# Synchronisation between the tensor and vector engines in the expert loop of the second feed-forward layer

A Trainium2 kernel in raw Bass, reviewed for correctness before it was run.

## The reference

~~~python
import numpy as np
import jax
import jax.numpy as jnp
def _softmax(x, axis=-1):
    return jax.nn.softmax(x, axis=axis)
def _gelu(x):
    return jax.nn.gelu(x, approximate=True)
def _silu(x):
    return jax.nn.silu(x)
def _sigmoid(x):
    return jax.nn.sigmoid(x)
def _layernorm(x, axis=-1, eps=1e-05):
    m = jnp.mean(x, axis=axis, keepdims=True)
    v = jnp.var(x, axis=axis, keepdims=True)
    return (x - m) / jnp.sqrt(v + eps)
def _scatter_add(tgt, idx, src, axis=0):
    return tgt.at[idx].add(src)
def _segment_sum(src, seg, n):
    return jax.ops.segment_sum(src, seg, n)
kernel_name = 'mk_flamingo_gated_d2_seqx_r8_975eb1'
def setup_inputs(seed: int=0):
    np.random.seed(seed)
    _w = jnp.asarray
    def _rec_inputs():
        import jax
        import jax.numpy as jnp
        _rk = jax.random.key(seed)
        x = -0.0002928 + 1 * jax.random.normal(jax.random.fold_in(_rk, 1), (8, 128, 128), jnp.float32)
        _lenS = 128 - jax.random.randint(jax.random.fold_in(_rk, 7), (8,), 0, max(1, 128 // 4) + 1, jnp.int32)
        _lenS2 = 128 - jax.random.randint(jax.random.fold_in(_rk, 8), (8,), 0, max(1, 128 // 4) + 1, jnp.int32)
        _ctx_1024P = jax.random.normal(jax.random.fold_in(_rk, 11), (8, 16, 128), jnp.float32)
        _ctx_1024c = jax.random.dirichlet(jax.random.fold_in(_rk, 511), 0.3 * jnp.ones((16,), jnp.float32), (8, 128))
        _ctx_1024t = jnp.einsum('bsk,bkd->bsd', _ctx_1024c, _ctx_1024P)
        _ctx_1024t = _ctx_1024t * jax.lax.rsqrt(jnp.mean(jnp.square(_ctx_1024t)) + 1e-12) * 0.953939
        ctx_1024 = -1.39393e-06 + 0.999914 * (_ctx_1024t + 0.3 * jax.random.normal(jax.random.fold_in(_rk, 611), (8, 128, 128), jnp.float32))
        _g = jax.random.normal(jax.random.fold_in(_rk, 9001), (2, 2), jnp.float32)
        _g = jnp.sign(_g) * jnp.maximum(jnp.abs(_g), 1.0) + (_g == 0) * 1.0
        g_xattn = _g[0]
        g_ffn = _g[1]
        return (x, ctx_1024, g_xattn, g_ffn)
    x, ctx_1024, g_xattn, g_ffn = _rec_inputs()
    def _L0_xattn_setup():
        import jax, jax.numpy as jnp
        import numpy as np
        D_MODEL = 128
        N_HEADS = 16
        D_K = D_MODEL // N_HEADS
        LOCAL_WINDOW = 128
        GLOBAL_TOKENS = 16
        def sparse_mask(seq_len):
            i = jnp.arange(seq_len)[:, None]
            j = jnp.arange(seq_len)[None, :]
            local = jnp.abs(i - j) <= LOCAL_WINDOW
            glob = (i < GLOBAL_TOKENS) | (j < GLOBAL_TOKENS)
            causal = j <= i
            return ((local | glob) & causal)[None, None]
        key = jax.random.key(seed)
        ks = jax.random.split(key, 11)
        B, S = (2, 256)
        std = 1.0 / np.sqrt(D_MODEL)
        inp = {'query': jax.random.normal(ks[0], (B, S, D_MODEL), jnp.float32), 'key': jax.random.normal(ks[1], (B, S, D_MODEL), jnp.float32), 'value': jax.random.normal(ks[2], (B, S, D_MODEL), jnp.float32), 'w_q': jax.random.normal(ks[3], (D_MODEL, D_MODEL), jnp.float32) * std, 'b_q': jnp.zeros((D_MODEL,), jnp.float32), 'w_k': jax.random.normal(ks[4], (D_MODEL, D_MODEL), jnp.float32) * std, 'b_k': jnp.zeros((D_MODEL,), jnp.float32), 'w_v': jax.random.normal(ks[5], (D_MODEL, D_MODEL), jnp.float32) * std, 'b_v': jnp.zeros((D_MODEL,), jnp.float32), 'w_o': jax.random.normal(ks[6], (D_MODEL, D_MODEL), jnp.float32) * std, 'b_o': jnp.zeros((D_MODEL,), jnp.float32)}
        return inp
    _L0_xattn_all = _L0_xattn_setup()
    _L0_xattn_in = {k: v for k, v in _L0_xattn_all.items() if k in ('w_q', 'b_q', 'w_k', 'b_k', 'w_v', 'b_v', 'w_o', 'b_o')}
    del _L0_xattn_all
    def _L0_ffn_setup():
        import jax, jax.numpy as jnp
        import numpy as np
        HIDDEN = 128
        INNER = 512
        def _weight_quant(w):
            scale = 1.0 / jnp.clip(jnp.mean(jnp.abs(w)), 1e-05)
            wq = jnp.clip(jnp.round(w * scale), -1.0, 1.0) / scale
            return w + jax.lax.stop_gradient(wq - w)
        def _act_quant(x):
            scale = 127.0 / jnp.clip(jnp.max(jnp.abs(x), axis=-1, keepdims=True), 1e-05)
            xq = jnp.clip(jnp.round(x * scale), -128.0, 127.0) / scale
            return x + jax.lax.stop_gradient(xq - x)
        def _bitlinear(x, w):
            return jnp.einsum('bsi,oi->bso', _act_quant(x), _weight_quant(w))
        key = jax.random.key(seed)
        k0, k1, k2, k3 = jax.random.split(key, 4)
        x = jax.random.normal(k0, (4, 256, HIDDEN), dtype=jnp.float32)
        w_gate = jax.random.normal(k1, (INNER, HIDDEN), dtype=jnp.float32) / np.sqrt(HIDDEN)
        w_up = jax.random.normal(k2, (INNER, HIDDEN), dtype=jnp.float32) / np.sqrt(HIDDEN)
        w_down = jax.random.normal(k3, (HIDDEN, INNER), dtype=jnp.float32) / np.sqrt(INNER)
        return {'x': x, 'w_gate': w_gate, 'w_up': w_up, 'w_down': w_down}
    _L0_ffn_all = _L0_ffn_setup()
    _L0_ffn_in = {k: v for k, v in _L0_ffn_all.items() if k in ('w_gate', 'w_up', 'w_down')}
    del _L0_ffn_all
    def _L1_xattn_setup():
        import jax, jax.numpy as jnp
        import numpy as np
        E = 128
        H = 16
        D = E // H
        key = jax.random.key(seed)
        ks = jax.random.split(key, 12)
        B, Tq, Tk = (2, 128, 1024)
        s = 0.02
        return {'hidden_states': jax.random.normal(ks[0], (B, Tq, E), jnp.float32), 'key_value_states': jax.random.normal(ks[1], (B, Tk, E), jnp.float32), 'Wq': jax.random.normal(ks[2], (E, E), jnp.float32) * s, 'bq': jnp.zeros((E,), jnp.float32), 'Wk': jax.random.normal(ks[3], (E, E), jnp.float32) * s, 'bk': jnp.zeros((E,), jnp.float32), 'Wv': jax.random.normal(ks[4], (E, E), jnp.float32) * s, 'bv': jnp.zeros((E,), jnp.float32), 'Wo': jax.random.normal(ks[5], (E, E), jnp.float32) * s, 'bo': jnp.zeros((E,), jnp.float32), 'stride': 16}
    _L1_xattn_all = _L1_xattn_setup()
    _L1_xattn_in = {k: v for k, v in _L1_xattn_all.items() if k in ('Wq', 'bq', 'Wk', 'bk', 'Wv', 'bv', 'Wo', 'bo')}
    del _L1_xattn_all
    def _L1_ffn_setup():
        import jax, jax.numpy as jnp
        import numpy as np
        DIM = 128
        MOE_HID = 64
        SHARED_HID = 256
        N_EXPERTS = 16
        TOP_K = 2
        NORM_TOPK_PROB = True
        key = jax.random.key(seed)
        ks = jax.random.split(key, 9)
        s = 0.02
        x = jax.random.normal(ks[0], (2, 128, DIM), dtype=jnp.float32)
        Wg = jax.random.normal(ks[1], (N_EXPERTS, DIM), dtype=jnp.float32) * s
        We_gate = jax.random.normal(ks[2], (N_EXPERTS, MOE_HID, DIM), dtype=jnp.float32) * s
        We_up = jax.random.normal(ks[3], (N_EXPERTS, MOE_HID, DIM), dtype=jnp.float32) * s
        We_down = jax.random.normal(ks[4], (N_EXPERTS, DIM, MOE_HID), dtype=jnp.float32) * s
        Ws_gate = jax.random.normal(ks[5], (SHARED_HID, DIM), dtype=jnp.float32) * s
        Ws_up = jax.random.normal(ks[6], (SHARED_HID, DIM), dtype=jnp.float32) * s
        Ws_down = jax.random.normal(ks[7], (DIM, SHARED_HID), dtype=jnp.float32) * s
        Wsg = jax.random.normal(ks[8], (1, DIM), dtype=jnp.float32) * s
        return {'x': x, 'Wg': Wg, 'We_gate': We_gate, 'We_up': We_up, 'We_down': We_down, 'Ws_gate': Ws_gate, 'Ws_up': Ws_up, 'Ws_down': Ws_down, 'Wsg': Wsg}
    _L1_ffn_all = _L1_ffn_setup()
    _L1_ffn_in = {k: v for k, v in _L1_ffn_all.items() if k in ('Wg', 'We_gate', 'We_up', 'We_down', 'Ws_gate', 'Ws_up', 'Ws_down', 'Wsg')}
    del _L1_ffn_all
    return {'x': x, 'ctx_1024': ctx_1024, 'g_xattn': g_xattn, 'g_ffn': g_ffn, 'L0_xattn_w_q': _L0_xattn_in['w_q'], 'L0_xattn_b_q': _L0_xattn_in['b_q'], 'L0_xattn_w_k': _L0_xattn_in['w_k'], 'L0_xattn_b_k': _L0_xattn_in['b_k'], 'L0_xattn_w_v': _L0_xattn_in['w_v'], 'L0_xattn_b_v': _L0_xattn_in['b_v'], 'L0_xattn_w_o': _L0_xattn_in['w_o'], 'L0_xattn_b_o': _L0_xattn_in['b_o'], 'L0_ffn_w_gate': _L0_ffn_in['w_gate'], 'L0_ffn_w_up': _L0_ffn_in['w_up'], 'L0_ffn_w_down': _L0_ffn_in['w_down'], 'L1_xattn_Wq': _L1_xattn_in['Wq'], 'L1_xattn_bq': _L1_xattn_in['bq'], 'L1_xattn_Wk': _L1_xattn_in['Wk'], 'L1_xattn_bk': _L1_xattn_in['bk'], 'L1_xattn_Wv': _L1_xattn_in['Wv'], 'L1_xattn_bv': _L1_xattn_in['bv'], 'L1_xattn_Wo': _L1_xattn_in['Wo'], 'L1_xattn_bo': _L1_xattn_in['bo'], 'L1_ffn_Wg': _L1_ffn_in['Wg'], 'L1_ffn_We_gate': _L1_ffn_in['We_gate'], 'L1_ffn_We_up': _L1_ffn_in['We_up'], 'L1_ffn_We_down': _L1_ffn_in['We_down'], 'L1_ffn_Ws_gate': _L1_ffn_in['Ws_gate'], 'L1_ffn_Ws_up': _L1_ffn_in['Ws_up'], 'L1_ffn_Ws_down': _L1_ffn_in['Ws_down'], 'L1_ffn_Wsg': _L1_ffn_in['Wsg']}
def reference(x, ctx_1024, g_xattn, g_ffn, L0_xattn_w_q, L0_xattn_b_q, L0_xattn_w_k, L0_xattn_b_k, L0_xattn_w_v, L0_xattn_b_v, L0_xattn_w_o, L0_xattn_b_o, L0_ffn_w_gate, L0_ffn_w_up, L0_ffn_w_down, L1_xattn_Wq, L1_xattn_bq, L1_xattn_Wk, L1_xattn_bk, L1_xattn_Wv, L1_xattn_bv, L1_xattn_Wo, L1_xattn_bo, L1_ffn_Wg, L1_ffn_We_gate, L1_ffn_We_up, L1_ffn_We_down, L1_ffn_Ws_gate, L1_ffn_Ws_up, L1_ffn_Ws_down, L1_ffn_Wsg):
    import jax
    import jax.numpy as jnp
    def _L0_xattn_ref(query, key, value, w_q, b_q, w_k, b_k, w_v, b_v, w_o, b_o):
        import jax, jax.numpy as jnp
        import numpy as np
        D_MODEL = 128
        N_HEADS = 16
        D_K = D_MODEL // N_HEADS
        LOCAL_WINDOW = 128
        GLOBAL_TOKENS = 16
        def sparse_mask(seq_len):
            i = jnp.arange(seq_len)[:, None]
            j = jnp.arange(seq_len)[None, :]
            local = jnp.abs(i - j) <= LOCAL_WINDOW
            glob = (i < GLOBAL_TOKENS) | (j < GLOBAL_TOKENS)
            causal = j <= i
            return ((local | glob) & causal)[None, None]
        B, S, _ = query.shape
        def proj(x, w, b):
            y = x @ w.T + b
            return y.reshape(B, S, N_HEADS, D_K).transpose(0, 2, 1, 3)
        q = proj(query, w_q, b_q)
        k = proj(key, w_k, b_k)
        v = proj(value, w_v, b_v)
        scores = jnp.einsum('bhqd,bhkd->bhqk', q, k) / np.sqrt(D_K).astype(np.float32)
        mask = sparse_mask(S)
        scores = jnp.where(mask, scores, -jnp.inf)
        attn = jax.nn.softmax(scores, axis=-1)
        out = jnp.einsum('bhqk,bhkd->bhqd', attn, v)
        out = out.transpose(0, 2, 1, 3).reshape(B, S, D_MODEL)
        return out @ w_o.T + b_o
    def _L0_ffn_ref(x, w_gate, w_up, w_down):
        import jax, jax.numpy as jnp
        import numpy as np
        HIDDEN = 128
        INNER = 512
        def _weight_quant(w):
            scale = 1.0 / jnp.clip(jnp.mean(jnp.abs(w)), 1e-05)
            wq = jnp.clip(jnp.round(w * scale), -1.0, 1.0) / scale
            return w + jax.lax.stop_gradient(wq - w)
        def _act_quant(x):
            scale = 127.0 / jnp.clip(jnp.max(jnp.abs(x), axis=-1, keepdims=True), 1e-05)
            xq = jnp.clip(jnp.round(x * scale), -128.0, 127.0) / scale
            return x + jax.lax.stop_gradient(xq - x)
        def _bitlinear(x, w):
            return jnp.einsum('bsi,oi->bso', _act_quant(x), _weight_quant(w))
        gate = jax.nn.silu(_bitlinear(x, w_gate))
        up = _bitlinear(x, w_up)
        return _bitlinear(gate * up, w_down)
    def _L1_xattn_ref(hidden_states, key_value_states, Wq, bq, Wk, bk, Wv, bv, Wo, bo, stride):
        import jax, jax.numpy as jnp
        import numpy as np
        E = 128
        H = 16
        D = E // H
        B, Tq, _ = hidden_states.shape
        Tk = key_value_states.shape[1]
        scaling = D ** (-0.5)
        Q = (hidden_states @ Wq.T + bq).reshape(B, Tq, H, D).transpose(0, 2, 1, 3)
        K = (key_value_states @ Wk.T + bk).reshape(B, Tk, H, D).transpose(0, 2, 1, 3)
        V = (key_value_states @ Wv.T + bv).reshape(B, Tk, H, D).transpose(0, 2, 1, 3)
        m = Tk // stride
        idx = jnp.arange(H)[:, None] + stride * jnp.arange(m)[None, :]
        gather = idx[None, :, :, None]
        Kg = jnp.take_along_axis(K, gather, axis=2)
        Vg = jnp.take_along_axis(V, gather, axis=2)
        scores = jnp.einsum('bhqd,bhkd->bhqk', Q, Kg) * scaling
        attn = jax.nn.softmax(scores, axis=-1)
        out = jnp.einsum('bhqk,bhkd->bhqd', attn, Vg)
        out = out.transpose(0, 2, 1, 3).reshape(B, Tq, E)
        return out @ Wo.T + bo
    def _L1_ffn_ref(x, Wg, We_gate, We_up, We_down, Ws_gate, Ws_up, Ws_down, Wsg):
        import jax, jax.numpy as jnp
        import numpy as np
        DIM = 128
        MOE_HID = 64
        SHARED_HID = 256
        N_EXPERTS = 16
        TOP_K = 2
        NORM_TOPK_PROB = True
        B, S, D = x.shape
        xt = x.reshape(-1, D)
        gates = jax.nn.softmax(xt @ Wg.T, axis=-1)
        scores, inds = jax.lax.top_k(gates, TOP_K)
        if NORM_TOPK_PROB:
            scores = scores / jnp.sum(scores, axis=-1, keepdims=True)
        g = jnp.einsum('td,ehd->teh', xt, We_gate)
        u = jnp.einsum('td,ehd->teh', xt, We_up)
        h = jax.nn.silu(g) * u
        y_all = jnp.einsum('teh,edh->ted', h, We_down)
        y_sel = jnp.take_along_axis(y_all, inds[:, :, None], axis=1)
        y = jnp.sum(y_sel * scores[:, :, None], axis=1)
        shared = jax.nn.silu(xt @ Ws_gate.T) * (xt @ Ws_up.T) @ Ws_down.T
        y = y + jax.nn.sigmoid(xt @ Wsg.T) * shared
        return y.reshape(B, S, D)
    x = x + jnp.tanh(g_xattn[0]) * _L0_xattn_ref(_layernorm(x, axis=-1), ctx_1024, ctx_1024, L0_xattn_w_q, L0_xattn_b_q, L0_xattn_w_k, L0_xattn_b_k, L0_xattn_w_v, L0_xattn_b_v, L0_xattn_w_o, L0_xattn_b_o)
    x = x + jnp.tanh(g_ffn[0]) * _L0_ffn_ref(_layernorm(x, axis=-1), L0_ffn_w_gate, L0_ffn_w_up, L0_ffn_w_down)
    x = x + jnp.tanh(g_xattn[1]) * _L1_xattn_ref(_layernorm(x, axis=-1), ctx_1024, L1_xattn_Wq, L1_xattn_bq, L1_xattn_Wk, L1_xattn_bk, L1_xattn_Wv, L1_xattn_bv, L1_xattn_Wo, L1_xattn_bo, 16)
    x = x + jnp.tanh(g_ffn[1]) * _L1_ffn_ref(_layernorm(x, axis=-1), L1_ffn_Wg, L1_ffn_We_gate, L1_ffn_We_up, L1_ffn_We_down, L1_ffn_Ws_gate, L1_ffn_Ws_up, L1_ffn_Ws_down, L1_ffn_Wsg)
    return x
_drawn_inputs = setup_inputs
def setup_inputs(seed=0):
    import zlib
    import numpy as np
    out = dict(_drawn_inputs(seed))
    spreads = {'g_ffn': (-1.0, 0.6),
     'L0_xattn_b_q': (0.0, 0.431),
     'L0_xattn_b_k': (0.0, 0.8),
     'L0_xattn_b_v': (0.0, 0.1),
     'L0_xattn_b_o': (0.0, 0.1),
     'L1_xattn_bq': (0.0, 0.8),
     'L1_xattn_bk': (0.0, 0.8),
     'L1_xattn_bv': (0.0, 0.42),
     'L1_xattn_bo': (0.0, 0.1)}
    factors = {'L1_xattn_Wq': 8.0,
     'L1_xattn_Wk': 8.0,
     'L1_ffn_Wg': 8.0,
     'L1_ffn_We_gate': 8.0,
     'L1_ffn_We_up': 8.0,
     'L1_ffn_We_down': 8.0,
     'L1_ffn_Ws_gate': 8.0,
     'L1_ffn_Ws_up': 8.0,
     'L1_ffn_Ws_down': 8.0,
     'L1_ffn_Wsg': 8.0}
    for name, (base, spread) in spreads.items():
        noise = np.random.default_rng([zlib.crc32(name.encode()), seed]).standard_normal(out[name].shape)
        drawn = base * np.exp(spread * noise) if base else spread * noise
        out[name] = jnp.asarray(drawn.astype(out[name].dtype))
    for name, factor in factors.items():
        out[name] = (out[name] * factor).astype(out[name].dtype)
    return out
~~~

## The kernel before

This version failed with a data race:

~~~text
PsumBankConflict: PSUM bank conflict (core 0): DVE READ(bank4) and the earlier PE WRITE(bank4) both use PSUM bank 4, partitions 0-31, and nothing orders them: the earlier instruction is PE instruction #698 and engine DVE is only synchronized with PE instructions through #697. Two engines may not access one 2048-byte PSUM bank within the same 32-partition quadrant at the same time, reads included and whether or not their bytes overlap (here partitions 0-127 on PE and 0-127 on DVE): the bank is one single-ported RAM per partition and the hardware does not arbitrate. On trn2 the NEFF runs to completion and NRT reports TRAINIUM_NC_ERROR_TYPE_PSUM_COLLISION (NRT_EXEC_COMPLETED_WITH_ERR, code 1004), a colliding read can return corrupted data and a colliding Activation or DVE write is mostly dropped; measured for every pairing of a PE write, an Activation read or write and a DVE read or write in one block, clean across quadrants and across banks. Order the two with a semaphore wait, or put them on different banks. (neuron-cc's scheduler fences such pairs, in a pass concourse does not run; Tile serializes the accesses to each PSUM bank.)
Prior Instruction I-2008 :  PE Matmult out=[dt.float32@bank4_set:[[512, 128], [1, 512]]] in=[dt.bfloat16@wT_set:[[1024, 51], [1, 512]], dt.bfloat16@sels_set:[[1280, 51], [1, 128]]] start_tensor_calc=True stop_tensor_calc=True tile_size=(64, 128) tile_position=(0, 0)  update:S[e_Gp]++1
[cut]
~~~

Parts that the change does not touch are left out, as marked.

~~~python
from contextlib import ExitStack
import numpy as np
import concourse.bass as bass
from concourse import mybir
F32 = mybir.dt.float32
BF16 = mybir.dt.bfloat16
ALU = mybir.AluOpType
ACT = mybir.ActivationFunctionType
AX = mybir.AxisListType
B, S, D = 8, 128, 128
H, DK = 16, 8
NG, NQ = 4, 4
QW = 32
VW = DK + 1
INNER = 512
KEYS = 8
HALF = 4
NE, HID, SHARED = 16, 64, 256
NR = NE + 1
NC = (NE * HID + SHARED) // 128
SCALE = float(DK) ** -0.5
EPS = 1e-5
QMIN = 1e-5
MAGIC = 1.5 * 2.0 ** 23
MASKED = -1e30
A_WQ, A_WK, A_WV, A_WO, A_ID = 0, 512, 1024, 1152, 1280
A_BQ, A_BK, A_BV, A_GX, A_GF = 1408, 1412, 1416, 1417, 1419
A_COLS = 1421
L_WQ, L_WK, L_WV, L_WO, L_MK, L_MV = (128 * k for k in range(6))
L_BQ, L_BK, L_BV = 768, 769, 770
L_COLS = 771
def build(nc, x, ctxT, aw, rows, fw, lw, sel, ew, out):
    es = ExitStack()
    with es:
        def sb(name, shape, dt=F32):
            return es.enter_context(nc.sbuf_tensor(name, shape, dt))
        def sem(name):
            return es.enter_context(nc.semaphore(name))
        bank = [es.enter_context(nc.psum_tensor(f"bank{i}", [128, 512], F32)) for i in range(8)]
# ... lines 40 to 90 left out
        W = HALF * 128
# ... lines 92 to 123 left out
        names = """ld_x ld_c ld_a ld_r ld_f ld_l ld_s ld_e stored ident_ok const_ok gates_ok v_proj v_ok
# ... lines 125 to 129 left out
            n4r t4p t4s lgp lgs r_top r_two r_rest r_chosen r_le r_ex r_exc r_den r_rden r_wt r_split wTp wTs
            e_Gp e_gp e_up e_silr e_tr e_hr e_yp e_res""".split()
        sm = {n: sem(n) for n in names}
        block = es.enter_context(nc.Block())
# ... lines 134 to 284 left out
        def _(dve):
            V = nc.vector
# ... lines 287 to 333 left out
                    dve.wait_ge(sm["a_S"], 4 * n + j + 1)
                    V.tensor_reduce(mx[:, u, j, :], bank[j][:, :].rearrange("p (g k) -> p g k", g=NG), AX.X,
                                    ALU.max).then_inc(sm["a_mx"], 1)
                def sub(j):
                    dve.wait_ge(sm["a_mx"], 4 * n + j + 1)
                    if not first:
                        dve.wait_ge(sm["a_exp"], 4 * n + j - 3)
                    V.tensor_tensor(sx[:, j, :].rearrange("p (g k) -> p g k", g=NG),
                                    bank[j][:, :].rearrange("p (g k) -> p g k", g=NG),
                                    mx[:, u, j, :].unsqueeze(2).to_broadcast([128, NG, S]),
                                    ALU.subtract).then_inc(sm["a_sub"], 1)
                if not last:
                    normalize(xn[:, 1 - u, :], n + 1).then_inc(sm["a_xn"], 1)
                if not first:
                    heads_out(n - 1)
                top(0)
                top(1)
                sub(0)
                if not last:
                    k_copy(n + 1, 1 - u)
                top(2)
                sub(1)
                if not first:
                    residual(n - 1)
                top(3)
                sub(2)
                sub(3)
                if not last:
                    q_copy(n + 1, 1 - u)
            dve.wait_ge(sm["ld_a"], 16)
            k_copy(0, 0)
            q_copy(0, 0)
            dve.wait_ge(sm["gates_ok"], 1)
            attn(0, 0, True, False)
            dve.wait_ge(sm["ld_f"], 16)
            V.tensor_reduce(fabs[:, :], fws[:, :].rearrange("p (m n) -> p m n", m=3), AX.X, ALU.add,
                            apply_absolute_value=True).then_inc(sm["w_abs"], 1)
            dve.wait_ge(sm["w_sum"], 1)
            V.tensor_scalar(fmean[:, :], bank[6][:, 0:3], 1.0 / (INNER * D), None, ALU.mult).then_inc(sm["w_mean"], 1)
            dve.wait_ge(sm["w_mean"], 1)
            V.tensor_scalar(fclip[:, :], fmean[:, :], QMIN, None, ALU.max).then_inc(sm["w_clip"], 1)
            dve.wait_ge(sm["w_clip"], 1)
            V.reciprocal(fscale[:, :], fclip[:, :]).then_inc(sm["w_scale"], 1)
            V.tensor_scalar(fdeq[:, 0:2], fclip[:, 0:2], 1.0 / 127.0, None, ALU.mult).then_inc(sm["w_deq"], 1)
            V.tensor_scalar(fdeq[:, 2:3], fclip[:, 2:3], 1.0 / 127.0, tg[:, 2:3], ALU.mult, ALU.mult)\
                .then_inc(sm["w_deq"], 1)
            with dve.Fori(0, B // 2 - 1) as i:
                attn(2 * i + 1, 1, False, False)
                attn(2 * i + 2, 0, False, False)
            attn(B - 1, 1, False, True)
            heads_out(B - 1)
            dve.wait_ge(sm["ld_l"], 16)
            for s in range(2):
                dve.wait_ge(sm["k3p"], s + 1)
                V.scalar_tensor_tensor(kb[:, s, :].rearrange("p (b t) -> p b t", b=HALF),
                                       bank[s][:, :].rearrange("p (b t) -> p b t", b=HALF), lws[:, L_BK:L_BK + 1],
                                       lws[:, L_MK:L_MK + S].unsqueeze(1).to_broadcast([128, HALF, S]),
                                       ALU.add, ALU.mult).then_inc(sm["k3s"], 1)
                dve.wait_ge(sm["v3p"], s + 1)
                V.tensor_tensor(vb[:, s, :].rearrange("p (b t) -> p b t", b=HALF),
                                bank[2 + s][:, :].rearrange("p (b t) -> p b t", b=HALF),
                                lws[:, L_MV:L_MV + D].unsqueeze(1).to_broadcast([128, HALF, D]),
                                ALU.mult).then_inc(sm["v3s"], 1)
            residual(B - 1)
            aggregate(1)
            def x_quant(n, u):
                at = lambda k: STEPS1 * n + k
                normalize(f_xn[:, :], n).then_inc(sm["f_xstep"], 1)
                dve.wait_ge(sm["f_xstep"], at(1))
                V.tensor_reduce(f_a[:, 0:1], f_xn[:, :], AX.X, ALU.max,
                                apply_absolute_value=True).then_inc(sm["f_xstep"], 1)
                dve.wait_ge(sm["f_xstep"], at(2))
                V.tensor_scalar(f_a[:, 1:2], f_a[:, 0:1], QMIN, None, ALU.max).then_inc(sm["f_xstep"], 1)
                dve.wait_ge(sm["f_xstep"], at(3))
                V.tensor_scalar(f_deq[:, u, :], fdeq[:, 0:2], f_a[:, 1:2], None, ALU.mult).then_inc(sm["f_xstep"], 1)
                V.reciprocal(f_a[:, 2:3], f_a[:, 1:2]).then_inc(sm["f_xstep"], 1)
                dve.wait_ge(sm["f_xstep"], at(5))
                V.tensor_scalar(f_t[:, :], f_xn[:, :], f_a[:, 2:3], 127.0, ALU.mult, ALU.mult).then_inc(sm["f_xstep"], 1)
                dve.wait_ge(sm["f_xstep"], at(6))
                V.tensor_scalar(f_xq[:, u, :], f_t[:, :], MAGIC, MAGIC, ALU.add, ALU.subtract).then_inc(sm["f_xqr"], 1)
            def ffn_residual(n, u):
                dve.wait_ge(sm["f_yp"], n + 1)
                V.scalar_tensor_tensor(tok(x_all, n), bank[6][:, 0:D], f_ah[:, u, 3:4], tok(x_all, n),
                                       ALU.mult, ALU.add).then_inc(sm["f_res"], 1)
                dve.wait_ge(sm["f_res"], n + 1)
                V.bn_stats(tok(stats, n, 6), tok(x_all, n)).then_inc(sm["ln_stats"], 1)
            def ffn(n, u, first, last):
                at = lambda k: STEPS2 * n + k
                if not last:
                    x_quant(n + 1, 1 - u)
                dve.wait_ge(sm["f_up"], n + 1)
                dve.wait_ge(sm["f_silr"], n + 1)
                V.scalar_tensor_tensor(f_h[:, u, :], bank[3 + u][:, :], f_deq[:, u, 1:2], f_sil[:, u, :],
                                       ALU.mult, ALU.mult).then_inc(sm["f_hr"], 1)
                dve.wait_ge(sm["f_hr"], n + 1)
                V.tensor_reduce(f_ah[:, u, 0:1], f_h[:, u, :], AX.X, ALU.max,
                                apply_absolute_value=True).then_inc(sm["f_hstep"], 1)
                dve.wait_ge(sm["f_hstep"], at(1))
                V.tensor_scalar(f_ah[:, u, 1:2], f_ah[:, u, 0:1], QMIN, None, ALU.max).then_inc(sm["f_hstep"], 1)
                dve.wait_ge(sm["f_hstep"], at(2))
                V.reciprocal(f_ah[:, u, 4:5], f_ah[:, u, 1:2]).then_inc(sm["f_hstep"], 1)
                dve.wait_ge(sm["f_hstep"], at(3))
                V.tensor_scalar(f_ah[:, u, 2:3], f_ah[:, u, 4:5], 127.0, None, ALU.mult).then_inc(sm["f_hstep"], 1)
                V.tensor_scalar(f_ah[:, u, 3:4], f_ah[:, u, 1:2], fdeq[:, 2:3], None, ALU.mult).then_inc(sm["f_hstep"], 1)
                if not first:
                    ffn_residual(n - 1, 1 - u)
                dve.wait_ge(sm["f_htr"], n + 1)
                V.tensor_scalar(f_hq[:, u, :], f_ht[:, :], MAGIC, MAGIC, ALU.add, ALU.subtract).then_inc(sm["f_hqr"], 1)
            dve.wait_ge(sm["w_deq"], 2)
            x_quant(0, 0)
            ffn(0, 0, True, False)
            with dve.Fori(0, B // 2 - 1) as i:
                ffn(2 * i + 1, 1, False, False)
                ffn(2 * i + 2, 0, False, False)
            ffn(B - 1, 1, False, True)
            dve.wait_ge(sm["f_hstep"], STEPS2 * B)
            ffn_residual(B - 1, 1)
            aggregate(2)
            for s in range(2):
                for b in range(HALF):
                    last = normalize(n3[:, s, b * D:(b + 1) * D], HALF * s + b)
                last.then_inc(sm["n3r"], 1)
            for s in range(2):
                dve.wait_ge(sm["s3p"], s + 1)
                sc = bank[2 + s][:, :].rearrange("p (b j h) -> p b h j", b=HALF, h=H)
                V.tensor_reduce(m3[:, s, :].rearrange("p (b h) -> p b h", h=H), sc, AX.X, ALU.max).then_inc(sm["m3r"], 1)
            for s in range(2):
                dve.wait_ge(sm["m3r"], s + 1)
                V.tensor_tensor(s3[:, s, :].rearrange("p (b j h) -> p b j h", b=HALF, h=H),
                                bank[2 + s][:, :].rearrange("p (b j h) -> p b j h", b=HALF, h=H),
                                m3[:, s, :].rearrange("p (b h) -> p b h", h=H).unsqueeze(2)
                                .to_broadcast([128, HALF, KEYS, H]), ALU.subtract).then_inc(sm["s3r"], 1)
            for s in range(2):
                dve.wait_ge(sm["p3r"], s + 1)
                V.tensor_reduce(m3[:, s, :].rearrange("p (b h) -> p b h", h=H),
                                p3[:, s, :].rearrange("p (b j h) -> p b h j", b=HALF, h=H), AX.X,
                                ALU.add).then_inc(sm["l3r"], 1)
            for s in range(2):
                dve.wait_ge(sm["l3r"], s + 1)
                V.reciprocal(l3[:, s, :], m3[:, s, :]).then_inc(sm["r3r"], 1)
            for s in range(2):
                dve.wait_ge(sm["o3p"], s + 1)
                dve.wait_ge(sm["r3r"], s + 1)
                V.tensor_tensor(o3[:, s, :].rearrange("p (n e) -> p n e", e=DK),
                                bank[4 + s][:, :].rearrange("p (n e) -> p n e", e=DK),
                                l3[:, s, :].unsqueeze(2).to_broadcast([128, HALF * H, DK]),
                                ALU.mult).then_inc(sm["o3r"], 1)
            for s in range(2):
                dve.wait_ge(sm["y3p"], s + 1)
                xs = x_all[:, s * W:(s + 1) * W]
                V.scalar_tensor_tensor(xs, bank[6 + s][:, :], tg[:, 1:2], xs, ALU.mult, ALU.add).then_inc(sm["x3r"], 1)
            for b in range(B):
                dve.wait_ge(sm["x3r"], b // HALF + 1)
                V.bn_stats(stats[:, 6 * b:6 * b + 6], x_all[:, b * D:(b + 1) * D]).then_inc(sm["ln_stats"], 1)
            aggregate(3)
            for s in range(2):
                for b in range(HALF):
                    last = normalize(n4[:, s, b * D:(b + 1) * D], HALF * s + b)
                last.then_inc(sm["n4r"], 1)
            dve.wait_ge(sm["const_ok"], 4)
            dve.wait_ge(sm["lgs"], 1)
            for b in range(B):
                V.max(top8[:, b, :], lg[:, b, 0:NE]).then_inc(sm["r_top"], 1)
            dve.wait_ge(sm["r_top"], B)
            V.tensor_copy(top2[:, :, 0:2], top8[:, :, 0:2]).then_inc(sm["r_two"], 1)
            V.tensor_tensor(le[:, :, 0:NE], lg[:, :, 0:NE], top8[:, :, 0:1].to_broadcast([128, B, NE]),
                            ALU.subtract).then_inc(sm["r_le"], 1)
            V.tensor_scalar(le[:, :, NE:NR], lg[:, :, NE:NR], -1.0, None, ALU.mult).then_inc(sm["r_le"], 1)
            dve.wait_ge(sm["r_two"], 1)
            for b in range(B):
                V.match_replace(rest[:, b, :], top2[:, b, :], lg[:, b, 0:NE], MASKED).then_inc(sm["r_rest"], 1)
            dve.wait_ge(sm["r_rest"], B)
            V.tensor_tensor(chosen[:, :, :], rest[:, :, :], lg[:, :, 0:NE], ALU.not_equal).then_inc(sm["r_chosen"], 1)
            dve.wait_ge(sm["r_chosen"], 1)
            dve.wait_ge(sm["r_ex"], 1)
            V.tensor_tensor(exc[:, :, 0:NE], ex[:, :, 0:NE], chosen[:, :, :], ALU.mult).then_inc(sm["r_exc"], 1)
            V.tensor_scalar(den[:, :, 1:2], ex[:, :, NE:NR], 1.0, None, ALU.add).then_inc(sm["r_den"], 1)
            V.memset(exc[:, :, NE:NR], 1.0).then_inc(sm["r_exc"], 1)
            dve.wait_ge(sm["r_exc"], 2)
            V.tensor_reduce(den[:, :, 0:1], exc[:, :, 0:NE], AX.X, ALU.add).then_inc(sm["r_den"], 1)
            dve.wait_ge(sm["r_den"], 2)
            V.reciprocal(rden[:, :, :], den[:, :, :]).then_inc(sm["r_rden"], 1)
            dve.wait_ge(sm["r_rden"], 1)
            V.tensor_tensor(wt[:, :, 0:NE], exc[:, :, 0:NE], rden[:, :, 0:1].to_broadcast([128, B, NE]),
                            ALU.mult).then_inc(sm["r_wt"], 1)
            V.tensor_tensor(wt[:, :, NE:NR], exc[:, :, NE:NR], rden[:, :, 1:2], ALU.mult).then_inc(sm["r_wt"], 1)
            dve.wait_ge(sm["r_wt"], 2)
            V.tensor_copy(whi[:, :, 0, :], wt[:, :, :]).then_inc(sm["r_split"], 1)
            dve.wait_ge(sm["r_split"], 1)
            V.tensor_tensor(wr1[:, :, :], wt[:, :, :], whi[:, :, 0, :], ALU.subtract).then_inc(sm["r_split"], 1)
            dve.wait_ge(sm["r_split"], 2)
            V.tensor_copy(whi[:, :, 1, :], wr1[:, :, :]).then_inc(sm["r_split"], 1)
            dve.wait_ge(sm["r_split"], 3)
            V.tensor_tensor(whi[:, :, 2, :], wr1[:, :, :], whi[:, :, 1, :], ALU.subtract).then_inc(sm["r_split"], 1)
            for k in range(2 * NC):
                s, c, u = k // NC, k % NC, k % 2
                dve.wait_ge(sm["e_silr"], k + 1)
                dve.wait_ge(sm["e_up"], k + 1)
                V.tensor_tensor(e_t[:, u, :], e_sil[:, u, :], bank[2 + u][:, :], ALU.mult).then_inc(sm["e_tr"], 1)
                dve.wait_ge(sm["e_tr"], k + 1)
                if k >= 2:
                    dve.wait_ge(sm["e_yp"], k - 1)
                V.tensor_tensor(e_h[:, u, :], e_t[:, u, :], bank[4 + u][:, :], ALU.mult).then_inc(sm["e_hr"], 1)
                if c == NC - 1:
                    dve.wait_ge(sm["e_yp"], k + 1)
                    xs = x_all[:, s * W:(s + 1) * W]
                    V.scalar_tensor_tensor(xs, bank[6 + s][:, :], tg[:, 3:4], xs, ALU.mult, ALU.add)\
                        .then_inc(sm["e_res"], 1)
        @block.tensor
        def _(pe):
            mm = nc.tensor.matmul
            pe.wait_ge(sm["ld_a"], 16)
            pe.wait_ge(sm["ld_c"], 16)
            pe.wait_ge(sm["const_ok"], 4)
            for s in range(2):
                for b in range(HALF):
                    last = mm(bank[4 + s][:, b * D:(b + 1) * D], cT[:, (HALF * s + b) * S:(HALF * s + b + 1) * S],
                              a[:, A_WV:A_WV + D], start=True, stop=True)
                last.then_inc(sm["v_proj"], 1)
            def xT(n, u):
                pe.wait_ge(sm["a_xn"], n + 1)
                nc.tensor.transpose(bank[6][:, 0:S], xn[:, u, :], ident).then_inc(sm["a_xT"], 1)
            def k_proj(n):
                pe.wait_ge(sm["a_xTs"], n + 1)
                for g in range(NG):
                    last = mm(bank[6][:, g * S:(g + 1) * S], a[:, A_WK + 128 * g:A_WK + 128 * (g + 1)], tok(cT, n),
                              start=True, stop=True)
                last.then_inc(sm["a_K"], 1)
            def q_proj(n, u):
                pe.wait_ge(sm["a_ks"], n + 1)
                for g in range(NG):
                    last = mm(bank[6][:, g * S:(g + 1) * S], a[:, A_WQ + 128 * g:A_WQ + 128 * (g + 1)], xnT[:, u, :],
                              start=True, stop=True)
                last.then_inc(sm["a_Q"], 1)
            def oT_heads(n):
                pe.wait_ge(sm["a_on"], n + 1)
                nc.tensor.transpose(bank[7][:, 256:384], on[:, :], ident).then_inc(sm["a_OT"], 1)
            def y_proj(n):
                pe.wait_ge(sm["a_OTs"], n + 1)
                mm(bank[7][:, 384:512], ones_row[:, :], bo[:, 0:D], start=True, stop=False)
                mm(bank[7][:, 384:512], oT[:, :], a[:, A_WO:A_WO + D], start=False, stop=True).then_inc(sm["a_y"], 1)
            def attn(n, u, first, last):
                pe.wait_ge(sm["a_qs"], n + 1)
                if not first:
                    pe.wait_ge(sm["a_sub"], 4 * n)
                for j in range(NQ):
                    mm(bank[j][:, :], identb[:, :], maskb[:, :].unsqueeze(1).to_broadcast([128, NG, S]),
                       start=True, stop=False)
                for g in range(NG):
                    for j in range(NQ):
                        rows = slice(QW * j, QW * (j + 1))
                        ins = mm(bank[j][:, g * S:(g + 1) * S], qT[rows, u, g * S:(g + 1) * S],
                                 kT[rows, u, g * S:(g + 1) * S], start=False, stop=(g == NG - 1))
                        if g == NG - 1:
                            ins.then_inc(sm["a_S"], 1)
                if not last:
                    xT(n + 1, 1 - u)
                if not first:
                    oT_heads(n - 1)
                if not last:
                    k_proj(n + 1)
                if not first:
                    y_proj(n - 1)
                def transposes(j):
                    pe.wait_ge(sm["a_exp"], 4 * n + j + 1)
                    if not first or j >= 2:
                        pe.wait_ge(sm["a_Ts"], 4 * n + j - 1)
                    for g in range(NG):
                        last = nc.tensor.transpose(bank[4 + j % 2][:, g * S:(g + 1) * S],
                                                   pr[:, j, g * S:(g + 1) * S], ident)
                    last.then_inc(sm["a_T"], 1)
                def pv(j):
                    pe.wait_ge(sm["a_Ts"], 4 * n + j + 1)
                    if j == 0 and not first:
                        pe.wait_ge(sm["a_res"], n)
                    for g in range(NG):
                        h = NQ * g + j
                        last = mm(bank[7][:, h * VW:(h + 1) * VW], pT[:, j % 2, g * S:(g + 1) * S],
                                  vaug[:, bass.ds(n * (H * VW) + h * VW, VW)], start=True, stop=True)
                    last.then_inc(sm["a_PV"], 1)
                transposes(0)
                transposes(1)
                pv(0)
                if not last:
                    q_proj(n + 1, 1 - u)
                transposes(2)
                pv(1)
                transposes(3)
                pv(2)
                pv(3)
            pe.wait_ge(sm["ident_ok"], 4)
            xT(0, 0)
            k_proj(0)
            q_proj(0, 0)
            pe.wait_ge(sm["v_ok"], 3)
            pe.wait_ge(sm["ld_r"], 16)
            attn(0, 0, True, False)
            pe.wait_ge(sm["a_qs"], 2)
            pe.wait_ge(sm["w_abs"], 1)
            mm(bank[6][:, 0:3], ones_sq[:, :], fabs[:, :], start=True, stop=True).then_inc(sm["w_sum"], 1)
            pe.wait_ge(sm["w_mean"], 1)
            with pe.Fori(0, B // 2 - 1) as i:
                attn(2 * i + 1, 1, False, False)
                attn(2 * i + 2, 0, False, False)
            attn(B - 1, 1, False, True)
            pe.wait_ge(sm["a_sub"], 4 * B)
            pe.wait_ge(sm["ld_l"], 16)
            for s in range(2):
                mm(bank[s][:, :], lws[:, L_WK:L_WK + D], cT[:, s * W:(s + 1) * W],
                   start=True, stop=True).then_inc(sm["k3p"], 1)
                for b in range(HALF):
                    n = HALF * s + b
                    last = mm(bank[2 + s][:, b * D:(b + 1) * D], cT[:, n * S:(n + 1) * S], lws[:, L_WV:L_WV + D],
                              start=True, stop=True)
                last.then_inc(sm["v3p"], 1)
            oT_heads(B - 1)
            y_proj(B - 1)
            def x_part(n, u, first):
                pe.wait_ge(sm["f_xqr"], n + 1)
                if not first:
                    pe.wait_ge(sm["f_xqTs"], n)
                nc.tensor.transpose(bank[0][:, :].bitcast(BF16)[:, 0:S], f_xq[:, u, :], identb[:, :]).then_inc(sm["f_xqTp"], 1)
            def gate_up(n, u, first):
                pe.wait_ge(sm["f_xqTs"], n + 1)
                if not first:
                    pe.wait_ge(sm["f_silr"], n - 1)
                    pe.wait_ge(sm["f_hr"], n - 1)
                mm(bank[1 + u][:, :], f_xqT[:, u, :], fq[:, 0, :], start=True, stop=True).then_inc(sm["f_gp"], 1)
                mm(bank[3 + u][:, :], f_xqT[:, u, :], fq[:, 1, :], start=True, stop=True).then_inc(sm["f_up"], 1)
            def down(n, u, first):
                pe.wait_ge(sm["f_hqr"], n + 1)
                if not first:
                    pe.wait_ge(sm["f_hTs"], n)
                for c in range(4):
                    last = nc.tensor.transpose(bank[5][:, :].bitcast(BF16)[:, c * S:(c + 1) * S],
                                               f_hq[:, u, c * 128:(c + 1) * 128], identb[:, :])
                last.then_inc(sm["f_hTp"], 1)
                pe.wait_ge(sm["f_hTs"], n + 1)
                if not first:
                    pe.wait_ge(sm["f_res"], n)
                for c in range(4):
                    last = mm(bank[6][:, 0:D], f_hqT[:, u, c * S:(c + 1) * S], fq[:, 2, c * D:(c + 1) * D],
                              start=(c == 0), stop=(c == 3))
                last.then_inc(sm["f_yp"], 1)
            pe.wait_ge(sm["w_q"], 3)
            x_part(0, 0, True)
            gate_up(0, 0, True)
            x_part(1, 1, False)
            gate_up(1, 1, True)
            down(0, 0, True)
            with pe.Fori(0, B // 2 - 1) as i:
                x_part(2 * i + 2, 0, False)
                gate_up(2 * i + 2, 0, False)
                down(2 * i + 1, 1, False)
                x_part(2 * i + 3, 1, False)
                gate_up(2 * i + 3, 1, False)
                down(2 * i + 2, 0, False)
            down(B - 1, 1, False)
            hb = lambda s, b: slice((HALF * s + b) * S, (HALF * s + b + 1) * S)
            pe.wait_ge(sm["k3s"], 2)
            pe.wait_ge(sm["v3s"], 2)
            pe.wait_ge(sm["f_res"], B)
            for s in range(2):
                pe.wait_ge(sm["n3r"], s + 1)
                for b in range(HALF):
                    last = nc.tensor.transpose(bank[s][:, b * S:(b + 1) * S], n3[:, s, b * D:(b + 1) * D], ident)
                last.then_inc(sm["t3p"], 1)
            for s in range(2):
                pe.wait_ge(sm["t3s"], s + 1)
                mm(bank[s][:, :], lws[:, L_WQ:L_WQ + D], nT3[:, s, :], start=True, stop=True).then_inc(sm["q3p"], 1)
            for s in range(2):
                pe.wait_ge(sm["q3s"], s + 1)
                for b in range(HALF):
                    last = mm(bank[2 + s][:, b * S:(b + 1) * S], q3[:, s, b * S:(b + 1) * S],
                              kb[:, s, b * S:(b + 1) * S], start=True, stop=True)
                last.then_inc(sm["s3p"], 1)
            for s in range(2):
                pe.wait_ge(sm["p3r"], s + 1)
                for b in range(HALF):
                    last = nc.tensor.transpose(bank[s][:, b * S:(b + 1) * S], p3[:, s, b * S:(b + 1) * S], ident)
                last.then_inc(sm["pt3p"], 1)
            for s in range(2):
                pe.wait_ge(sm["pt3s"], s + 1)
                for b in range(HALF):
                    last = mm(bank[4 + s][:, b * S:(b + 1) * S], pT3[:, s, b * S:(b + 1) * S],
                              vb[:, s, b * S:(b + 1) * S], start=True, stop=True)
                last.then_inc(sm["o3p"], 1)
            for s in range(2):
                pe.wait_ge(sm["o3r"], s + 1)
                for b in range(HALF):
                    last = nc.tensor.transpose(bank[s][:, b * S:(b + 1) * S], o3[:, s, b * D:(b + 1) * D], ident)
                last.then_inc(sm["ot3p"], 1)
            for s in range(2):
                pe.wait_ge(sm["ot3s"], s + 1)
                mm(bank[6 + s][:, :], ones_row[:, :], bo[:, D:2 * D].unsqueeze(1).to_broadcast([1, HALF, D]),
                   start=True, stop=False)
                for b in range(HALF):
                    last = mm(bank[6 + s][:, b * D:(b + 1) * D], oT3[:, s, b * S:(b + 1) * S], lws[:, L_WO:L_WO + D],
                              start=False, stop=(b == HALF - 1))
                last.then_inc(sm["y3p"], 1)
            for s in range(2):
# ... lines 735 to 752 left out
            def project(k):
# ... lines 754 to 763 left out
                mm(bank[4 + u][:, :], sels[:, c * 128:(c + 1) * 128], wT[:, s * W:(s + 1) * W],
                   start=True, stop=True).then_inc(sm["e_Gp"], 1)
            def expert(c):
                return [ews[:, (3 * c + m) * 128:(3 * c + m + 1) * 128] for m in range(3)]
# ... lines 768 to 780 left out
def kernel(**inputs):
# ... lines 782 to 812 left out
    sel = np.tile((np.arange(NR)[:, None] == owner[None, :]), (3, 1)).astype(ml_dtypes.bfloat16)
# ... lines 814 to 822 left out
    args = {k[3:]: nc.dram_tensor(k, v.shape, mybir.dt.from_np(v.dtype), kind="ExternalInput").ap()
            for k, v in arrays.items()}
    out = nc.dram_tensor("out_x", (S, B * D), F32, kind="ExternalOutput").ap()
# ... lines 826 to 829 left out
~~~

## The change

The expert loop runs 20 steps, each projecting 128 hidden units for 512 tokens into three PSUM banks: the gate projection, the up projection, and a selector product that spreads the routing weights over the hidden rows. The vector engine multiplies the SiLU result by the up bank, then by the routing bank, and hands the product to the down projection. The change makes the vector engine wait for the routing matmul of the same step before it reads that bank. The arithmetic is unchanged.

~~~diff
--- before.py
+++ after.py
@@ -530,8 +530,9 @@
                 dve.wait_ge(sm["e_silr"], k + 1)
                 dve.wait_ge(sm["e_up"], k + 1)
                 V.tensor_tensor(e_t[:, u, :], e_sil[:, u, :], bank[2 + u][:, :], ALU.mult).then_inc(sm["e_tr"], 1)
                 dve.wait_ge(sm["e_tr"], k + 1)
+                dve.wait_ge(sm["e_Gp"], k + 1)
                 if k >= 2:
                     dve.wait_ge(sm["e_yp"], k - 1)
                 V.tensor_tensor(e_h[:, u, :], e_t[:, u, :], bank[4 + u][:, :], ALU.mult).then_inc(sm["e_hr"], 1)
                 if c == NC - 1:
~~~

## The check

The check is the build for the chip, then a run in the instruction-level simulator with its race detector on. The run must end, and the outputs must be finite and agree with the reference within bounds. The ways it can end:

A. it passes
B. a data race: two accesses to the same memory (SBUF, PSUM or DRAM) that nothing orders, a PSUM bank conflict among them
C. a semaphore race: a wait that different increments can meet, or an increment or clear that is not ordered with a wait and can change what the wait sees
D. deadlock or hang: instructions wait on each other for ever, whether the build finds the cycle, the simulator stops, or the run times out
E. NaN or inf turns up in an output or on the way
F. wrong values: finite, but they differ from the reference by more than the check allows
G. a read of memory that was never written or still holds another tile's data, or an access out of bounds
H. the build refuses the kernel: no space, an operand or instruction that the hardware rules do not allow, or a check of the builder such as low-precision accumulation
I. the chip stops the program with an error

## The review, before the run

**The reported conflict.** PE writes the routing product with `mm(bank[4 + u][:, :], sels[...], wT[...])` and increments `e_Gp`. DVE reads the bank in `V.tensor_tensor(e_h[:, u, :], e_t[:, u, :], bank[4 + u][:, :], ALU.mult)`. Before the change, DVE's newest PE wait at that point was `e_up`.

The report agrees. The visible PE code issues 671 instructions up to `y3p`: 8 value projections, 512 in the first attention, 1 weight sum, 10, 88 in the first FFN, and 52 in the second attention. If the hidden part adds 8 transposes, 8 logit matmuls and 8 weight transposes, that makes 695. Gate, up and routing of step 0 are then #696 to #698, and the report has #698 unordered with DVE synchronised through #697. `dve.wait_ge(sm["e_Gp"], k + 1)` names that matmul's own increment and stands directly ahead of the read.

**Counts.** `NC` = (16·64 + 256)/128 = 10, so k runs 0 to 19. Each `project(k)` ends with one increment of `e_Gp`, and step k waits for k + 1. The visible increments come from PE alone, in program order, so the wait for 1 to 20 can only be met by the intended matmul. No visible code clears it.

**Deadlock.** The new wait needs `project(k)` to finish. Reuse of banks 0 to 5 can only require steps up to k - 2, and DVE has issued `e_hr` for k - 2 before it reaches step k. At step 9 DVE also waits `e_yp >= 10`. The down projection of step 9 needs `e_hr >= 10`, which is already issued. If `project(10)` precedes it on PE, that needs only the consumers of step 8. No cycle appears. PE had already issued #698 in the failing run, so the `wT` copy is reachable.

**Reuse of the routing bank.** `project(k + 2)` overwrites `bank[4 + u]` and must follow the DVE read of step k. Lines 754 to 763 are hidden. With an order of `project(k + 1)` then down of step k, the `e_hr` wait of that down already orders the overwrite, even with no explicit wait in `project`. It also covers the gate and up banks, because DVE waits `e_silr` and `e_tr` before it issues `e_hr`.

**SBUF buffers.** `e_h[:, u, :]` is rewritten only after `e_yp >= k - 1`, which means the down projection of k - 2 has read it. `e_t` has a completion wait between write and read. Its rewrite two steps later follows the wait for `e_tr` of the intervening step on the in-order engine.

**Banks 6 and 7.** The residual reads `bank[6 + s]` only at c = 9, after `e_yp >= k + 1`. The other half accumulates in the other bank.

**Operand rules.** Each of the two multiplies has one PSUM input, within the VectorE limit given on the Trainium skill page "PSUM — Partial Sum Buffer". The added line is a standalone wait and introduces no operand.

**Numerics.** `whi` holds a three-way bf16 split of the weights. `sel` is tiled three times over 17 rows, which matches the 51-row contraction. Hence the fp32 accumulator restores nearly full precision. The shared expert's weight is 1/(1 + exp(-l)), as the reference has it. The two `r_exc` and two `r_den` increments match their waits.

**Least trusted place.** The hidden down projection, lines 768 to 780, deserves the least trust. Four token blocks share one bank and accumulate over ten steps. A `start` on every block at c = 0 would clear the written bits of the earlier blocks and lose their first partial sum. The visible `y3p` code opens its bank once and then uses `start=False`, so the author knows the rule. The previous run stopped at step 0, so steps 1 to 19, the output store and the final values are unproven.

Chances: A 0.81, B 0.07, C 0.01, D 0.02, E 0.01, F 0.06, G 0.01, H 0.005, I 0.005.

Forecast: A.

## The result

The version passed the check.

## Why

The earlier version failed and this one passes, and one line separates them. That pins the explanation of the fault that was reported.

**The routing bank, read after write.** PE ends each `project(k)` with `mm(bank[4 + u][:, :], sels[...], wT[...])` and `.then_inc(sm["e_Gp"], 1)`. DVE reads that bank in `V.tensor_tensor(e_h[:, u, :], e_t[:, u, :], bank[4 + u][:, :], ALU.mult)`. Before the change DVE had waited for `e_up` and `e_silr` of step k, and neither follows the routing matmul. The message says the same: the write is PE #698, it carries `update:S[e_Gp]++1`, and DVE is "only synchronized with PE instructions through #697". The reader stopped exactly one matmul short. `dve.wait_ge(sm["e_Gp"], k + 1)` supplies that edge.

**Counts.** `NC` is (16·64 + 256)/128 = 10, so `for k in range(2 * NC)` runs k = 0 to 19 and the wait asks for 1 to 20. With one increment for each `project`, the k-th wait can be met only by the matmul of step k. Three slips were near, none of them run:
- With `k` in place of `k + 1`, the wait at step 0 would ask for 0 and hold nothing back, so the same conflict would remain.
- With `k + 2`, step 19 would ask for 21 when only 20 increments come, and DVE would stop there if not at an earlier step.
- With the wait behind the multiply, the read would again be unordered.

**The older wait for `e_yp` does not stand in for it.** It is skipped for k < 2. From k = 2 it asks for k - 1, which is the down projection of step k - 2. Whether that comes before or after `project(k)` on PE depends on lines left out.

**Reuse of the routing bank.** `project(k + 2)` writes `bank[4 + u]` again and must follow the DVE read of step k. The waits that PE makes there are left out above. The pass with the race detector on shows that the run was ordered; it does not show by which line.

**The SBUF buffer `e_h`.** DVE writes `e_h[:, u, :]` again every second step. `dve.wait_ge(sm["e_yp"], k - 1)` holds the write until the down projection of k - 2 is counted. Without it, and with `project(k)` ahead of that down projection on PE, DVE could overwrite the operand of a matmul that still has to read it (not run); in the other order the wait for `e_up` of step k already covers it. The lines that decide this are left out.

**`e_t`.** The write and the read are on the same engine, with `dve.wait_ge(sm["e_tr"], k + 1)` between them.

**The residual.** At c = 9, that is k = 9 and k = 19, DVE waits for `e_yp` of 10 and 20 before it reads `bank[6 + s]`.

**Values.** The change moves no operand. The pass shows that the outputs, which rest on the accumulation in banks 6 and 7 and on the three-part bf16 routing weights, agree with the reference within the bounds.

The message alone does not settle which trip the earlier run stopped at. Bank 4 means u = 0, so k was even; if PE instructions are numbered from 1 and two matmuls precede the routing one in `project`, the number #698 gives k = 0 only if the left-out PE lines issue 24 instructions before the loop. The cost of the added wait is not shown either.

## On a chip

The routing read now hangs on an increment attached to the matmul itself, which the Trainium skill page "PSUM — Partial Sum Buffer" says fires on completion, so this pair should not raise the collision error on hardware. No chip run is shown: timing stays open.

## The review in hindsight

The forecast was right. The step that decided it was to match the instruction in the message to its increment and to check that the added wait "names that matmul's own increment and stands directly ahead of the read". Counting 20 increments against waits for 1 to 20 showed that no target of the new line is out of reach; the hang doubt also needed the argument under Deadlock that `project(k)` does not wait for the consumers of step k, which rests partly on lines left out.

One statement was too firm for the ground given. "The previous run stopped at step 0" rests on a sum that the review itself opened with an "if": 8 transposes, 8 logit matmuls and 8 weight transposes in lines that are left out. The message alone fixes only bank 4, hence an even k. The caution drawn from it, that later steps and final values were unproven, was still sound, because a run that ends at a conflict says nothing about what follows.

The reuse of the routing bank was argued from a supposed order of `project(k + 1)` before the down projection of step k. It was marked as supposed, and the lines are not shown.

## What to carry to other kernels

When a consumer reads several PSUM banks filled by consecutive matmuls, check for each bank that what the consumer waits for covers its own last matmul, as the increment of that matmul or of a later one does; where nothing else orders the pair, a wait on the neighbour one instruction earlier leaves a conflict, as #697 against #698 did here. When a wait is added, count its target against all increments on the first and the last trip, since a target one too low can order nothing on the first trip and a target one too high can ask on the last trip for an increment that does not come. A run that stopped at a conflict proves nothing about later trips or values, so review those afresh.
